# A change to a kernel

A Trainium2 kernel in raw Bass. Each change is traced through the code before it is run; then its result is given, and at the end why.

## The inputs

The reference program's inputs, by name, type and shape:

~~~text
L0_attn_x: float32 [8, 1024, 256]
L0_attn_w_attn: float32 [256, 768]
L0_attn_w_proj: float32 [256, 256]
L0_ffn_router_weight: float32 [64, 256]
L0_ffn_expert_bias: float32 [64]
L0_ffn_w1: float32 [64, 256, 128]
L0_ffn_w2: float32 [64, 128, 256]
L0_ffn_sw1: float32 [512, 256]
L0_ffn_sw2: float32 [256, 512]
L1_attn_W_qkv: float32 [256, 768]
L1_attn_b_qkv: float32 [768]
L1_attn_W_out: float32 [256, 256]
L1_attn_b_out: float32 [256]
L1_ffn_router_w: float32 [256, 8]
L1_ffn_router_bias: float32 []
L1_ffn_gate_w: float32 [8, 256, 128]
L1_ffn_up_w: float32 [8, 256, 128]
L1_ffn_down_w: float32 [8, 128, 256]
L1_ffn_s_gate_w: float32 [256, 512]
L1_ffn_s_up_w: float32 [256, 512]
L1_ffn_s_down_w: float32 [512, 256]
~~~

## The kernel

This version passes the check below. Parts that the changes do not touch are left out, as marked.

~~~python
import concourse.bass as bass
from concourse import mybir
from contextlib import ExitStack
fp32 = mybir.dt.float32
f32r = mybir.dt.float32r
bf16 = mybir.dt.bfloat16
u32 = mybir.dt.uint32
i32 = mybir.dt.int32
ALU = mybir.AluOpType
ACT = mybir.ActivationFunctionType
AX = mybir.AxisListType
B, T, C = 8, 1024, 256
N = B * T
NH, HD = 16, 16
P = 128
KC = C // P
BLK = 512
TPB = BLK // P
NBLK = N // BLK
GH = 4
NG = NH // GH
VW = HD + 1
# ... lines 23 to 26 left out
XW = C + E0
EPS = 1e-5
def take(eng, *pairs):
    for sem, n in pairs:
        eng.sem_inc(sem, -n)
class Phase:
    def __init__(self, nc, name):
        self.nc, self.name, self.ctx, self.sems = nc, name, ExitStack(), []
    def sb(self, name, shape, dt=fp32):
        return self.ctx.enter_context(self.nc.sbuf_tensor(f"{self.name}_{name}", shape, dt))
    def ps(self, name, shape, dt=fp32):
        return self.ctx.enter_context(self.nc.psum_tensor(f"{self.name}_{name}", shape, dt))
    def sem(self, name):
        self.sems.append(self.nc.alloc_semaphore(f"{self.name}_{name}"))
        return self.sems[-1]
    def __enter__(self):
        return self
    def __exit__(self, *a):
# ... lines 45 to 50 stand in the diff
        wh = ph.sb("wh", [P, KC, 3 * C], f32r)
        wl = ph.sb("wl", [P, KC, 3 * C], f32r)
        ident = ph.sb("ident", [P, P])
        mhalf = ph.sb("mhalf", [P, TPB])
        x = ph.sb("x", [P, 2, TPB, C])
        st = ph.sb("st", [P, TPB, 6])
        mv = ph.sb("mv", [P, TPB, 2])
# ... lines 58 to 92 stand in the diff
        v_v = v_d.rearrange("(b g j t p) c -> b j t p g c", b=B, g=NG, j=2, t=TPB, p=P)
        def rows(d):
            return d.rearrange("(b c p) (j t) -> b j p c t", b=B, p=P, j=2)
# ... lines 96 to 223 stand in the diff
    NPR = 4
    MBUF = 3
    SR = 4 * HD
# ... lines 227 to 242 left out
        consts = ph.sem("consts")
# ... lines 244 to 310 left out
                def load(g, j):
                    for name, dst, parts in (("qh", qs, (0, 1)), ("ql", qs, (2, 3)),
                                             ("kh", ks, (0, 2)), ("kl", ks, (1, 3))):
                        for r in parts:
                            e.dma_start(dst[r * HD:(r + 1) * HD, j].bitcast(fp32), src_rows[name][g]
                                        ).then_inc(stack_loaded[j], 16)
                    e.dma_start(vs[:, j], v_rows[g]).then_inc(stack_loaded[j], 16)
                    e.dma_start(maxima_row(j), zero[:]).then_inc(stack_loaded[j], 16)
# ... lines 319 to 522 left out
class Chain:
    def __init__(self, eng, sem):
        self.eng, self.sem, self.n = eng, sem, 0
    def __call__(self, ins):
        ins.then_inc(self.sem, 1)
        self.n += 1
        self.eng.wait_ge(self.sem, self.n)
    def settle(self):
        self(self.eng.drain())
    def close(self):
        if self.n:
            take(self.eng, (self.sem, self.n))
        self.n = 0
def identity(e, step, ident):
    step(e.memset(ident[:], 0.0))
    step(e.affine_select(out=ident[:], in_=ident[:], compare_op=ALU.not_equal, fill=1.0, base=0,
                         pattern=[[-1, ident.shape[0]]], channel_multiplier=1))
def split_weights(e, step, wf, wh, wl):
    step(e.tensor_copy(wh[:], wf[:]))
    step(e.tensor_tensor(wl[:], wf[:], wh[:].bitcast(fp32), ALU.subtract))
def parts3(ah, al, bh, bl):
    return ((ah, bh), (ah, bl), (al, bh))
def product(e, out, lhs, rhs, n_k, first=True, last=True, **kw):
    terms = [(a(k), b(k)) for k in range(n_k) for a, b in parts3(lhs[0], lhs[1], rhs[0], rhs[1])]
    for n, (a, b) in enumerate(terms):
        i = e.matmul(out, a, b, start=first and n == 0, stop=last and n == len(terms) - 1, **kw)
    return i
def variance(e, step, src, st, mv, ve, var_ready):
    for t in range(TPB):
        e.bn_stats(st[:, t], src[:, t])
    step.settle()
    for t in range(TPB):
        e.bn_aggr(mv[:, t], st[:, t])
    step.settle()
    e.tensor_scalar(ve[:], mv[:, :, 1], EPS, None, ALU.add).then_inc(var_ready, 1)
def scaling(e, mv, rs, nmr, rstd_ready, signal):
# ... lines 559 to 586 stand in the diff
        wf = ph.sb("wf", [P, KC, C + E])
        wh = ph.sb("wh", [P, KC, C + E], f32r)
        wl = ph.sb("wl", [P, KC, C + E], f32r)
        rbias = ph.sb("rbias", [P, NB])
        ident = ph.sb("ident", [P, P])
        mhalf = ph.sb("mhalf", [P, TPB])
# ... lines 593 to 599 left out
        st = ph.sb("st", [P, 2, TPB, 6])
        mv = ph.sb("mv", [P, 2, TPB, 2])
        ve = ph.sb("ve", [P, 2, TPB])
        rs = ph.sb("rs", [P, 2, TPB])
# ... lines 604 to 606 left out
        xn = ph.sb("xn", [P, 2, TPB, XW])
        xh = ph.sb("xh", [P, 2, KC, BLK], f32r)
        xl = ph.sb("xl", [P, 2, KC, BLK], f32r)
        sc = ph.sb("sc", [P, TPB, E])
        sb = ph.sb("sb", [P, TPB, E + 8 - K])
# ... lines 612 to 618 left out
        t_ps = ph.ps("t_ps", [P, KC, BLK])
# ... lines 620 to 630 left out
        w_loaded = ph.sem("w_loaded")
        pe_consts = ph.sem("pe_consts")
        pool_chain = ph.sem("pool_chain")
        dve_chain = ph.sem("dve_chain")
        o_loaded = [ph.sem(f"o_loaded{j}") for j in range(2)]
        x_loaded = [ph.sem(f"x_loaded{j}") for j in range(2)]
# ... lines 637 to 651 left out
        xn_ready = ph.sem("xn_ready")
        xn_turned = ph.sem("xn_turned")
        xh_ready = ph.sem("xh_ready")
        xl_ready = ph.sem("xl_ready")
# ... lines 656 to 672 left out
        with nc.Block() as block:
            @block.sync
            def _(e):
                def load_o(b, j):
# ... lines 677 to 686 stand in the diff
                        if layer == 0:
                            e.wait_ge(weights_ready, 1)
                            e.dma_start(tiles(xg_d[0:N])[d[0], d[1]], xn[:, d[1]]).then_inc(r_stored[d[1]], 16)
# ... lines 690 to 705 left out
                e.dma_start(rbias[:], rb_d.rearrange("(o n) -> o n", o=1).broadcast_to((P, NB))).then_inc(w_loaded, 16)
                if layer == 1:
                    e.dma_start(ybias[:], yb_d.rearrange("(o n) -> o n", o=1).broadcast_to((P, C))
                                ).then_inc(w_loaded, 16)
                for j in range(2):
# ... lines 711 to 728 stand in the diff
                identity(e, step, ident)
                step(e.memset(mhalf[:], -0.5))
                e.sem_inc(pe_consts, 1)
                step.close()
                def stages(a, b, c, d):
                    if c is not None:
                        e.wait_ge(xvar_ready, 1)
                        e.tensor_tensor(rs[:, 1], ve[:, 1], mhalf[:], ALU.pow).then_inc(xrstd_ready, 1)
                        take(e, (xvar_ready, 1))
                    if b is not None:
# ... lines 739 to 745 stand in the diff
                e.wait_ge(w_loaded, 48 if layer == 0 else 64)
                split_weights(e, step, wf, wh, wl)
# ... lines 748 to 812 left out
                def stages(a, b, c, d):
# ... lines 814 to 831 left out
                    if c is not None:
                        e.wait_ge(xh_ready, 1)
                        e.tensor_tensor(xl[:, c[1]], t_ps[:], xh[:, c[1]].bitcast(fp32), ALU.subtract
# ... lines 835 to 841 stand in the diff
                    e.sem_inc(x_stored[j], X_STORES)
                    e.sem_inc(r_stored[j], R_STORES)
                def stages(a, b, c, d):
# ... lines 845 to 874 left out
                    if c is not None:
                        e.wait_ge(xn_turned, 1)
                        e.activation(xh[:, c[1]], t_ps[:], ACT.Copy).then_inc(xh_ready, 1)
                        take(e, (xn_turned, 1))
                    if d is not None:
# ... lines 880 to 886 stand in the diff
            @block.tensor
            def _(e):
                e.wait_ge(pe_consts, 2)
# ... lines 890 to 896 left out
                def stages(a, b, c, d):
# ... lines 898 to 927 left out
                    if c is not None:
# ... lines 929 to 931 left out
                        take(e, (xn_ready, TPB))
                    if d is not None:
                        e.wait_ge(choice_ready, 1)
                        for t in range(TPB):
# ... lines 936 to 942 stand in the diff
    ROUNDS = CAP // 8
# ... lines 944 to 951 left out
        xh = ph.sb("xh", [P, 2, KC, BLK], f32r)
        xl = ph.sb("xl", [P, 2, KC, BLK], f32r)
# ... lines 954 to 964 left out
        ident = ph.sb("ident", [P, P])
# ... lines 966 to 968 left out
        w_loaded = ph.sem("w_loaded")
        w_split = ph.sem("w_split")
        pool_chain = ph.sem("pool_chain")
        dve_chain = ph.sem("dve_chain")
# ... lines 973 to 983 left out
        x_free = ph.sem("x_free")
# ... lines 985 to 990 left out
        stored = [ph.sem(f"stored{j}") for j in range(2)]
# ... lines 992 to 999 left out
                def load(b, j):
                    e.dma_start(xh[:, j].bitcast(fp32), turned(xh_d)[b, j]).then_inc(loaded[j], 16)
                    e.dma_start(xl[:, j].bitcast(fp32), turned(xl_d)[b, j]).then_inc(loaded[j], 16)
                def store(b, j):
                    e.wait_ge(out_ready, 1)
                    e.sem_inc(y_free, 1)
                    e.dma_start(acc0_v[b, j], out[:, j]).then_inc(stored[j], 16)
                    take(e, (out_ready, 1))
# ... lines 1008 to 1015 left out
                def blocks(first, last):
                    with e.Fori(first, last) as b:
                        reload(b, 0)
                        store(b - 1, 1)
                        reload(b, 1)
                        store(b, 0)
# ... lines 1022 to 1148 left out
def phase_experts(nc, slots, xg_d, w1_d, w2_d, acc0_d, acc1_d):
    PAIRS = E0 // 2
    SETS = 3
    NW = 2 * SETS
# ... lines 1153 to 1162 left out
        ident = ph.sb("ident", [P, P])
        t_ps = ph.ps("t_ps", [P, 2, BLK])
        h_ps = ph.ps("h_ps", [P, 2, BLK])
        y_ps = ph.ps("y_ps", [CAP, 2, BLK])
        pool_chain = ph.sem("pool_chain")
        ident_ready = ph.sem("ident_ready")
        w_loaded = [ph.sem(f"w_loaded{j}") for j in range(NW)]
# ... lines 1170 to 1172 left out
        xt_ready = ph.sem("xt_ready")
# ... lines 1174 to 1188 left out
                def load(expert, buf):
                    e.wait_ge(w_free, 1)
                    e.dma_start(w1[:, buf], w1_d.rearrange("e (k p) f -> e p k f", p=P)[expert]
                                ).then_inc(w_loaded[buf], 16)
                    e.dma_start(w2[:, buf], w2_d[expert]).then_inc(w_loaded[buf], 16)
                    take(e, (w_free, 1))
# ... lines 1195 to 1274 left out
def phase_linear_qkv(nc, x1_d, acc0_d, acc1_d, w_d, bqk_d, bv_d, x2_d, fq_d, fqh_d, fql_d, fkh_d, fkl_d, fkt_d, v_d):
    FE = 1e-4
    with Phase(nc, "lqk") as ph:
        wf = ph.sb("wf", [P, KC, 3 * C])
        wh = ph.sb("wh", [P, KC, 3 * C], f32r)
        wl = ph.sb("wl", [P, KC, 3 * C], f32r)
# ... lines 1281 to 1283 left out
        ident = ph.sb("ident", [P, P])
        mhalf = ph.sb("mhalf", [P, TPB])
# ... lines 1286 to 1290 left out
        st = ph.sb("st", [P, 2, TPB, 6])
        mv = ph.sb("mv", [P, 2, TPB, 2])
        ve = ph.sb("ve", [P, 2, TPB])
# ... lines 1294 to 1301 stand in the diff
        oh = ph.sb("oh", [P, 2, 4, BLK], f32r)
        ol = ph.sb("ol", [P, 2, 4, BLK], f32r)
        kt = ph.sb("kt", [P, 2, 2, TPB, P])
        vo = ph.sb("vo", [P, 2, TPB, NH, VW])
        t_ps = ph.ps("t_ps", [P, 2, BLK])
        qk = ph.ps("qk", [P, 4, BLK])
        vp = ph.ps("vp", [P, TPB, C])
        w_loaded = ph.sem("w_loaded")
        pe_consts = ph.sem("pe_consts")
        ones_ready = ph.sem("ones_ready")
        bias_ready = ph.sem("bias_ready")
        pool_chain = ph.sem("pool_chain")
        dve_chain = ph.sem("dve_chain")
        a_loaded = [ph.sem(f"a_loaded{j}") for j in range(2)]
        x_loaded = [ph.sem(f"x_loaded{j}") for j in range(2)]
# ... lines 1317 to 1325 left out
        xn_ready = ph.sem("xn_ready")
        xn_turned = ph.sem("xn_turned")
        xh_ready = ph.sem("xh_ready")
        xl_ready = ph.sem("xl_ready")
        qk_ready = ph.sem("qk_ready")
# ... lines 1331 to 1333 left out
        oh_ready = ph.sem("oh_ready")
        ol_ready = ph.sem("ol_ready")
# ... lines 1336 to 1338 left out
        v_ready = ph.sem("v_ready")
        vo_ready = ph.sem("vo_ready")
        x2_stored = [ph.sem(f"x2_stored{j}") for j in range(2)]
        stored = [ph.sem(f"stored{j}") for j in range(2)]
        STORES = 16 * (1 + 2 + 4 + 2)
# ... lines 1344 to 1348 left out
        v_v = v_d.rearrange("(b f j t p) c -> b j f p t c", b=B, f=2, j=2, t=TPB)
        with nc.Block() as block:
            @block.sync
            def _(e):
                def load(b, j):
                    e.dma_start(a0[:, j], tiles(acc0_d[0:N])[b, j]).then_inc(a_loaded[j], 16)
                    e.dma_start(a1[:, j], tiles(acc1_d[0:N])[b, j]).then_inc(a_loaded[j], 16)
                    e.dma_start(x1[:, j], tiles(x1_d)[b, j]).then_inc(x_loaded[j], 16)
                def stages(a, b, c):
                    if b is not None:
# ... lines 1359 to 1365 stand in the diff
                        j = c[1]
                        e.wait_ge(phi_ready, 4)
                        e.sem_inc(phi_relayed, 1)
                        e.dma_start(turned(fq_d)[c[0], j], phi[:, j, 0:2]).then_inc(stored[j], 16)
# ... lines 1370 to 1377 left out
                        for f in range(2):
                            e.dma_start(kt_v[c[0], j, f], kt[:, j, f]).then_inc(stored[j], 16)
                        take(e, (phi_ready, 4), (vo_ready, 1), (ol_ready, 4), (kt_ready, 1))
                e.dma_start(wf[:], w_d).then_inc(w_loaded, 16)
                e.dma_start(bqk[:], bqk_d).then_inc(w_loaded, 16)
# ... lines 1383 to 1389 stand in the diff
                identity(e, step, ident)
                step(e.memset(mhalf[:], -0.5))
                e.sem_inc(pe_consts, 1)
# ... lines 1393 to 1395 left out
                def stages(a, b, c):
                    if a is not None:
                        j = a[1]
                        e.wait_ge(a_loaded[j], 32)
                        e.tensor_tensor(a0[:, j], a0[:, j], a1[:, j], ALU.add).then_inc(sum_ready, 1)
                        take(e, (a_loaded[j], 32))
                    if b is not None:
                        e.wait_ge(xvar_ready, 1)
                        e.tensor_tensor(rs[:, 1], ve[:, 1], mhalf[:], ALU.pow).then_inc(xrstd_ready, 1)
                        take(e, (xvar_ready, 1))
                    if a is not None:
                        e.wait_ge(yvar_ready, 1)
                        e.tensor_tensor(rs[:, 0], ve[:, 0], mhalf[:], ALU.pow).then_inc(yrstd_ready, 1)
                        take(e, (yvar_ready, 1))
                    if c is not None:
                        j = c[1]
                        for k in range(4):
                            e.wait_ge(oh_ready, k + 1)
# ... lines 1414 to 1420 stand in the diff
                e.wait_ge(w_loaded, 48)
                step(e.tensor_scalar(wf[:, :, 0:C], wf[:, :, 0:C], HD ** -0.5, None, ALU.mult))
                step(e.tensor_scalar(bqk[:, 0:2], bqk[:, 0:2], HD ** -0.5, None, ALU.mult))
# ... lines 1424 to 1429 left out
                def stages(a, b, c):
# ... lines 1431 to 1446 left out
                    if c is not None:
# ... lines 1448 to 1454 left out
                        e.wait_ge(v_ready, 1)
                        e.tensor_tensor(vo[:, j, :, :, 0:HD], vp[:].rearrange("p t (h d) -> p t h d", d=HD),
                                        bv[:].rearrange("p (h d) -> p h d", d=HD).unsqueeze(1)
                                        .broadcast_to((P, TPB, NH, HD)), ALU.add).then_inc(vo_ready, 1)
# ... lines 1459 to 1468 stand in the diff
                for j in range(2):
                    e.sem_inc(x2_stored[j], 16)
                    e.sem_inc(stored[j], STORES)
# ... lines 1472 to 1479 left out
                def stages(a, b, c):
# ... lines 1481 to 1500 left out
                    if c is not None:
                        exponential(2)
                        high(c[1], 0)
                        exponential(3)
# ... lines 1505 to 1511 stand in the diff
                        high(c[1], 3)
                        e.wait_ge(k_turned, 1)
# ... lines 1514 to 1520 stand in the diff
            @block.tensor
            def _(e):
# ... lines 1523 to 1538 stand in the diff
                            e.wait_ge(xn_ready, t + 1)
                            for k in range(KC):
# ... lines 1541 to 1546 stand in the diff
                        e.wait_ge(phi_relayed, 1)
                        for f in range(2):
                            for t in range(TPB):
                                i = e.transpose(t_ps[:, f, t * P:(t + 1) * P],
# ... lines 1551 to 1557 stand in the diff
    with Phase(nc, "lin") as ph:
        qx = [ph.sb(f"qx{n}", [P, NBUF, F, T], f32r) for n in ("h", "l")]
        kk = [ph.sb(f"kk{n}", [P, NBUF, T], f32r) for n in ("h", "l")]
# ... lines 1561 to 1568 left out
        a_ps = ph.ps("a_ps", [P, 2, F // 2, P])
# ... lines 1570 to 1576 stand in the diff
        loaded = [ph.sem(f"loaded{j}") for j in range(NBUF)]
# ... lines 1578 to 1587 left out
        rows = {n: d.rearrange("(g p) t -> g p t", p=P) for n, d in
                (("fq", fq_d), ("fqh", fqh_d), ("fql", fql_d), ("fkh", fkh_d), ("fkl", fkl_d))}
        kt_rows = fkt_d.rearrange("(g k p) c -> g p k c", k=KB, p=P)
        v_rows = v_d.rearrange("(g k p) c -> g p k c", k=KB, p=P)
        o_rows = o_d.rearrange("(g s p) (h t) -> g h p s t", s=2, p=P, h=2)
# ... lines 1593 to 1603 stand in the diff
                    e.dma_start(kt[:, j], kt_rows[g]).then_inc(loaded[j], 16)
                    e.dma_start(vs[:, j], v_rows[g]).then_inc(loaded[j], 16)
                def outputs(g):
                    for h in range(2):
                        e.wait_ge(ot_ready, h + 1)
# ... lines 1609 to 1626 stand in the diff
                step(e.memset(own[:], 1.0))
                step(e.affine_select(out=own[:], in_=own[:], compare_op=ALU.is_ge, fill=0.0, base=0,
                                     pattern=[[-HD, F]], channel_multiplier=1))
# ... lines 1630 to 1644 stand in the diff
                    step(e.memset(state[:], 0.0))
# ... lines 1646 to 1707 left out
def phase_gated_ffn(nc, xh_d, xl_d, x3_d, wt_d, weights, out_d):
    NCH = E1 + SF1 // P
# ... lines 1710 to 1712 left out
        wh = [ph.sb(f"wh{n}", [P, KC, NCH * P], f32r) for n in ("g", "u", "d")]
        wl = [ph.sb(f"wl{n}", [P, KC, NCH * P], f32r) for n in ("g", "u", "d")]
        mhalf = ph.sb("mhalf", [P, TPB])
        xh = ph.sb("xh", [P, 2, KC, BLK], f32r)
        xl = ph.sb("xl", [P, 2, KC, BLK], f32r)
# ... lines 1718 to 1723 left out
        st = ph.sb("st", [P, TPB, 6])
        mv = ph.sb("mv", [P, TPB, 2])
        ve = ph.sb("ve", [P, TPB])
        rs = ph.sb("rs", [P, TPB])
# ... lines 1728 to 1735 left out
        dve_chain = ph.sem("dve_chain")
        pow_ready = ph.sem("pow_ready")
        x_loaded = [ph.sem(f"x_loaded{j}") for j in range(2)]
        w_loaded = [ph.sem(f"w_loaded{j}") for j in range(2)]
# ... lines 1740 to 1747 left out
        var_ready = ph.sem("var_ready")
        rstd_ready = ph.sem("rstd_ready")
# ... lines 1750 to 1752 left out
        stored = [ph.sem(f"stored{j}") for j in range(2)]
# ... lines 1754 to 1763 left out
                def load(b, j):
                    e.dma_start(xh[:, j].bitcast(fp32), turned(xh_d)[b, j]).then_inc(x_loaded[j], 16)
                    e.dma_start(xl[:, j].bitcast(fp32), turned(xl_d)[b, j]).then_inc(x_loaded[j], 16)
                    e.dma_start(wt[:, j], wt_rows[b, j].unsqueeze(0).broadcast_to((P, E1, BLK))
                                ).then_inc(w_loaded[j], 16)
                    e.dma_start(x3[:, j], tiles(x3_d)[b, j]).then_inc(w_loaded[j], 16)
                def store(b, j):
                    e.wait_ge(out_ready, 1)
                    e.dma_start(tiles(out_d)[b, j], yn[:, j]).then_inc(stored[j], 16)
                    take(e, (out_ready, 1))
# ... lines 1774 to 1922 left out
    rows = dram("expert_rows", N + DUMMY, XW)
# ... lines 1924 to 1985 left out
~~~

## The check

Each version is built for the chip and then run in the instruction-level simulator with its race detector on. The run must end, and the outputs must be finite and agree with the reference within bounds. A version can fail by a data race, a semaphore race, a deadlock, NaN or inf, wrong values, a read of memory that it has not written, or a refusal by the build. The simulator fills memory that was never written with NaN and refuses most reads of bytes that still belong to an earlier tile.

## Change 1, to the kernel above

~~~diff
--- before.py
+++ after.py
@@ -45,6 +45,19 @@
         self.nc.clear_and_free_semaphores(self.sems)
         self.nc.all_engine_barrier()
         return self.ctx.__exit__(*a)
+def pipeline(e, stages, depth, peeled=0):
+    start, last = depth // 2, 2 * B - 1
+    def blocks(n):
+        return [((n - s) // 2, (n - s) % 2) if 0 <= n - s <= last else None for s in range(depth)]
+    for n in range(2 * start):
+        stages(*blocks(n))
+    with e.Fori(start, B - peeled) as i:
+        for half in range(2):
+            stages(*((i - (s + 1 - half) // 2, (half - s) % 2) for s in range(depth)))
+    for n in range(2 * (B - peeled), last + depth):
+        stages(*blocks(n))
+def final(block):
+    return isinstance(block[0], int) and block[0] == B - 1
 def phase_qkv(nc, x_d, w_d, qh_d, ql_d, kh_d, kl_d, v_d):
     with Phase(nc, "qkv") as ph:
         wf = ph.sb("wf", [P, KC, 3 * C])
@@ -58,35 +71,34 @@
         ve = ph.sb("ve", [P, TPB])
         rs = ph.sb("rs", [P, TPB])
         xn = ph.sb("xn", [P, TPB, C])
-        xh = ph.sb("xh", [P, KC, BLK], f32r)
-        xl = ph.sb("xl", [P, KC, BLK], f32r)
+        xh = ph.sb("xh", [P, 2, KC, BLK], f32r)
+        xl = ph.sb("xl", [P, 2, KC, BLK], f32r)
         oh = ph.sb("oh", [P, 2, 4, BLK], f32r)
         ol = ph.sb("ol", [P, 2, 4, BLK], f32r)
         vo = ph.sb("vo", [P, 2, TPB, NH, VW])
-        tp = ph.ps("tp", [P, KC, BLK])
+        t_ps = ph.ps("t_ps", [P, KC, BLK])
         qk = ph.ps("qk", [P, 4, BLK])
-        vp = ph.ps("vp", [P, 2, 2, C])
+        vp = ph.ps("vp", [P, TPB, C])
         w_loaded = ph.sem("w_loaded")
-        w_chain = ph.sem("w_chain")
-        w_split = ph.sem("w_split")
-        consts = ph.sem("consts")
+        pe_consts = ph.sem("pe_consts")
+        ones_ready = ph.sem("ones_ready")
+        pool_chain = ph.sem("pool_chain")
+        dve_chain = ph.sem("dve_chain")
         x_loaded = [ph.sem(f"x_loaded{j}") for j in range(2)]
         x_free = ph.sem("x_free")
-        dve = ph.sem("dve")
         var_ready = ph.sem("var_ready")
         rstd_ready = ph.sem("rstd_ready")
         xn_ready = ph.sem("xn_ready")
-        xt_ready = ph.sem("xt_ready")
+        xn_turned = ph.sem("xn_turned")
         xh_ready = ph.sem("xh_ready")
-        xhl_ready = ph.sem("xhl_ready")
-        xhl_free = ph.sem("xhl_free")
+        xl_ready = ph.sem("xl_ready")
         qk_ready = ph.sem("qk_ready")
-        qkh_ready = ph.sem("qkh_ready")
-        qkl_ready = ph.sem("qkl_ready")
-        qk_free = ph.sem("qk_free")
+        oh_ready = ph.sem("oh_ready")
+        ol_ready = ph.sem("ol_ready")
         v_ready = ph.sem("v_ready")
-        v_out = ph.sem("v_out")
-        v_free = ph.sem("v_free")
+        vo_ready = ph.sem("vo_ready")
+        qk_read = ph.sem("qk_read")
+        v_read = ph.sem("v_read")
         stored = [ph.sem(f"stored{j}") for j in range(2)]
         STORES = 16 * (4 + TPB)
         x_v = x_d.rearrange("(b j t p) c -> b j p t c", j=2, t=TPB, p=P)
@@ -96,128 +108,131 @@
         with nc.Block() as block:
             @block.sync
             def _(e):
-                e.dma_start(wf[:], w_d).then_inc(w_loaded, 16)
                 def load(b, j):
                     e.dma_start(x[:, j], x_v[b, j]).then_inc(x_loaded[j], 16)
-                def store(b, j):
-                    for c in range(4):
-                        e.wait_ge(qkl_ready, c + 1)
-                        e.sem_inc(qk_free, 1)
-                    for d, s, c in ((qh_d, oh, 0), (kh_d, oh, 2), (ql_d, ol, 0), (kl_d, ol, 2)):
-                        e.dma_start(rows(d)[b, j], s[:, j, c:c + 2].bitcast(fp32)).then_inc(stored[j], 16)
-                    e.wait_ge(v_out, 2)
-                    e.sem_inc(v_free, 1)
-                    for t in range(TPB):
-                        e.dma_start(v_v[b, j, t], vo[:, j, t].rearrange("p (g h) d -> p g (h d)", g=NG)
-                                    ).then_inc(stored[j], 16)
-                    take(e, (qkl_ready, 4), (v_out, 2))
+                def stages(a, b):
+                    if a is not None and not final(a):
+                        e.wait_ge(x_free, 1)
+                        load(a[0] + 1, a[1])
+                        take(e, (x_free, 1))
+                    if b is not None:
+                        j = b[1]
+                        e.wait_ge(ol_ready, 4)
+                        for d, s, c in ((qh_d, oh, 0), (kh_d, oh, 2), (ql_d, ol, 0), (kl_d, ol, 2)):
+                            e.dma_start(rows(d)[b[0], j], s[:, j, c:c + 2].bitcast(fp32)).then_inc(stored[j], 16)
+                        e.sem_inc(qk_read, 1)
+                        e.wait_ge(vo_ready, 1)
+                        e.sem_inc(v_read, 1)
+                        for t in range(TPB):
+                            e.dma_start(v_v[b[0], j, t], vo[:, j, t].rearrange("p (g h) d -> p g (h d)", g=NG)
+                                        ).then_inc(stored[j], 16)
+                        take(e, (ol_ready, 4), (vo_ready, 1))
+                e.dma_start(wf[:], w_d).then_inc(w_loaded, 16)
                 for j in range(2):
                     load(0, j)
-                with e.Fori(0, B - 1) as b:
-                    for j in range(2):
-                        e.wait_ge(x_free, 1)
-                        load(b + 1, j)
-                        take(e, (x_free, 1))
-                        store(b, j)
-                for j in range(2):
-                    store(B - 1, j)
+                pipeline(e, stages, 2, peeled=1)
             @block.gpsimd
             def _(e):
-                e.memset(mhalf[:], -0.5)
-                e.memset(vo[:].rearrange("p j t h d -> p (j t h) d")[:, :, HD:VW], 1.0).then_inc(consts, 1)
-                e.memset(ident[:], 0.0).then_inc(consts, 1)
-                e.wait_ge(consts, 2)
-                e.affine_select(out=ident[:], in_=ident[:], compare_op=ALU.not_equal, fill=1.0, base=0,
-                                pattern=[[-1, P]], channel_multiplier=1).then_inc(w_split, 1)
-                with e.Fori(0, B):
-                    for j in range(2):
-                        e.wait_ge(var_ready, 1)
-                        e.tensor_tensor(rs[:], ve[:], mhalf[:], ALU.pow).then_inc(rstd_ready, 1)
-                        take(e, (var_ready, 1))
+                step = Chain(e, pool_chain)
+                identity(e, step, ident)
+                step(e.memset(mhalf[:], -0.5))
+                e.sem_inc(pe_consts, 1)
+                step(e.memset(vo[:].rearrange("p j t h d -> p (j t h) d")[:, :, HD:VW], 1.0))
+                e.sem_inc(ones_ready, 1)
+                step.close()
+                with e.Fori(0, 2 * B):
+                    e.wait_ge(var_ready, 1)
+                    e.tensor_tensor(rs[:], ve[:], mhalf[:], ALU.pow).then_inc(rstd_ready, 1)
+                    take(e, (var_ready, 1))
             @block.vector
             def _(e):
+                step = Chain(e, dve_chain)
                 e.wait_ge(w_loaded, 16)
-                e.tensor_scalar(wf[:, :, 0:C], wf[:, :, 0:C], HD ** -0.5, None, ALU.mult).then_inc(w_chain, 1)
-                e.wait_ge(w_chain, 1)
-                e.tensor_copy(wh[:], wf[:]).then_inc(w_chain, 1)
-                e.wait_ge(w_chain, 2)
-                e.tensor_tensor(wl[:], wf[:], wh[:].bitcast(fp32), ALU.subtract).then_inc(w_split, 1)
-                with e.Fori(0, B):
-                    for j in range(2):
+                step(e.tensor_scalar(wf[:, :, 0:C], wf[:, :, 0:C], HD ** -0.5, None, ALU.mult))
+                split_weights(e, step, wf, wh, wl)
+                e.sem_inc(pe_consts, 1)
+                step.close()
+                def stages(a, b):
+                    if a is not None:
+                        j = a[1]
                         e.wait_ge(x_loaded[j], 16)
-                        for t in range(TPB):
-                            e.bn_stats(st[:, t], x[:, j, t]).then_inc(dve, 1)
-                        for t in range(TPB):
-                            e.wait_ge(dve, t + 1)
-                            e.bn_aggr(mv[:, t], st[:, t]).then_inc(dve, 1)
-                        e.wait_ge(dve, 2 * TPB)
-                        e.tensor_scalar(ve[:], mv[:, :, 1], EPS, None, ALU.add).then_inc(var_ready, 1)
+                        variance(e, step, x[:, j], st, mv, ve, var_ready)
                         e.wait_ge(rstd_ready, 1)
                         for t in range(TPB):
                             e.tensor_scalar(xn[:, t], x[:, j, t], mv[:, t, 0:1], rs[:, t:t + 1],
                                             ALU.subtract, ALU.mult).then_inc(xn_ready, 1)
+                        take(e, (x_loaded[j], 16), (rstd_ready, 1))
+                    if b is not None:
+                        j = b[1]
+                        for c in range(4):
+                            e.wait_ge(oh_ready, c + 1)
+                            e.tensor_tensor(ol[:, j, c], qk[:, c], oh[:, j, c].bitcast(fp32),
+                                            ALU.subtract).then_inc(ol_ready, 1)
+                        take(e, (oh_ready, 4))
+                    if a is not None:
                         e.wait_ge(xh_ready, 1)
-                        e.sem_inc(x_free, 1)
-                        e.tensor_tensor(xl[:], tp[:], xh[:].bitcast(fp32), ALU.subtract).then_inc(xhl_ready, 1)
-                        for c in range(4):
-                            e.wait_ge(qkh_ready, c + 1)
-                            e.tensor_tensor(ol[:, j, c], qk[:, c], oh[:, j, c].bitcast(fp32),
-                                            ALU.subtract).then_inc(qkl_ready, 1)
-                        take(e, (dve, 2 * TPB), (rstd_ready, 1), (x_loaded[j], 16), (xh_ready, 1), (qkh_ready, 4))
+                        if not final(a):
+                            e.sem_inc(x_free, 1)
+                        e.tensor_tensor(xl[:, a[1]], t_ps[:], xh[:, a[1]].bitcast(fp32), ALU.subtract
+                                        ).then_inc(xl_ready, 1)
+                        take(e, (xh_ready, 1))
+                    step.close()
+                pipeline(e, stages, 2, peeled=1)
             @block.scalar
             def _(e):
-                e.sem_inc(stored[0], STORES)
-                e.sem_inc(stored[1], STORES)
-                e.sem_inc(xhl_free, 1)
-                e.wait_ge(consts, 1)
-                with e.Fori(0, B):
-                    for j in range(2):
-                        e.wait_ge(xt_ready, 1)
-                        e.wait_ge(xhl_free, 1)
-                        e.activation(xh[:], tp[:], ACT.Copy).then_inc(xh_ready, 1)
+                for j in range(2):
+                    e.sem_inc(stored[j], STORES)
+                e.wait_ge(ones_ready, 1)
+                def stages(a, b):
+                    if b is not None:
+                        j = b[1]
                         e.wait_ge(stored[j], STORES)
                         for c in range(4):
                             e.wait_ge(qk_ready, c + 1)
-                            e.activation(oh[:, j, c], qk[:, c], ACT.Copy).then_inc(qkh_ready, 1)
-                        for m in range(2):
-                            e.wait_ge(v_ready, m + 1)
-                            e.activation(vo[:, j, 2 * m:2 * m + 2, :, 0:HD],
-                                         vp[:, m].rearrange("p t (h d) -> p t h d", d=HD),
-                                         ACT.Copy).then_inc(v_out, 1)
-                        take(e, (xt_ready, 1), (xhl_free, 1), (stored[j], STORES), (qk_ready, 4), (v_ready, 2))
+                            e.activation(oh[:, j, c], qk[:, c], ACT.Copy).then_inc(oh_ready, 1)
+                    if a is not None:
+                        e.wait_ge(xn_turned, 1)
+                        e.activation(xh[:, a[1]], t_ps[:], ACT.Copy).then_inc(xh_ready, 1)
+                        take(e, (xn_turned, 1))
+                    if b is not None:
+                        e.wait_ge(v_ready, 1)
+                        e.activation(vo[:, j, :, :, 0:HD], vp[:].rearrange("p t (h d) -> p t h d", d=HD), ACT.Copy
+                                     ).then_inc(vo_ready, 1)
+                        take(e, (stored[j], STORES), (qk_ready, 4), (v_ready, 1))
+                pipeline(e, stages, 2)
                 for j in range(2):
                     e.wait_ge(stored[j], STORES)
             @block.tensor
             def _(e):
-                e.sem_inc(qk_free, 4)
-                e.sem_inc(v_free, 1)
-                e.wait_ge(w_split, 2)
-                with e.Fori(0, 2 * B):
-                    for t in range(TPB):
-                        e.wait_ge(xn_ready, t + 1)
-                        for k in range(KC):
-                            i = e.transpose(tp[:, k, t * P:(t + 1) * P], xn[:, t, k * P:(k + 1) * P], ident[:])
-                    i.then_inc(xt_ready, 1)
-                    e.wait_ge(xhl_ready, 1)
-                    for c in range(4):
-                        e.wait_ge(qk_free, c + 1)
-                        terms = [(wa, xa, k) for k in range(KC) for wa, xa in ((wh, xh), (wh, xl), (wl, xh))]
-                        for n, (wa, xa, k) in enumerate(terms):
-                            i = e.matmul(qk[:, c], wa[:, k, c * P:(c + 1) * P], xa[:, k],
-                                         start=n == 0, stop=n == len(terms) - 1)
-                        i.then_inc(qk_ready, 1)
-                    e.wait_ge(v_free, 1)
-                    for t in range(TPB):
-                        terms = [(xa, wa, k) for k in range(KC) for xa, wa in ((xh, wh), (xh, wl), (xl, wh))]
-                        for n, (xa, wa, k) in enumerate(terms):
-                            i = e.matmul(vp[:, t // 2, t % 2], xa[:, k, t * P:(t + 1) * P], wa[:, k, 2 * C:3 * C],
-                                         start=n == 0, stop=n == len(terms) - 1)
-                        if t == 1:
-                            i.then_inc(v_ready, 1)
-                        if t == TPB - 1:
-                            i.then_inc(xhl_free, 1)
-                            e.drain().then_inc(v_ready, 1)
-                    take(e, (xn_ready, TPB), (xhl_ready, 1), (qk_free, 4), (v_free, 1))
+                e.sem_inc(qk_read, 1)
+                e.sem_inc(v_read, 1)
+                e.wait_ge(pe_consts, 2)
+                def stages(a, b):
+                    if b is not None:
+                        j = b[1]
+                        e.wait_ge(xl_ready, 1)
+                        e.wait_ge(qk_read, 1)
+                        for c in range(4):
+                            cols = slice(c * P, (c + 1) * P)
+                            product(e, qk[:, c], (lambda k: wh[:, k, cols], lambda k: wl[:, k, cols]),
+                                    (lambda k: xh[:, j, k], lambda k: xl[:, j, k]), KC).then_inc(qk_ready, 1)
+                        take(e, (xl_ready, 1), (qk_read, 1))
+                    if a is not None:
+                        for t in range(TPB):
+                            e.wait_ge(xn_ready, t + 1)
+                            for k in range(KC):
+                                i = e.transpose(t_ps[:, k, t * P:(t + 1) * P], xn[:, t, k * P:(k + 1) * P], ident[:])
+                        i.then_inc(xn_turned, 1)
+                        take(e, (xn_ready, TPB))
+                    if b is not None:
+                        e.wait_ge(v_read, 1)
+                        for t in range(TPB):
+                            cols = slice(t * P, (t + 1) * P)
+                            i = product(e, vp[:, t], (lambda k: xh[:, j, k, cols], lambda k: xl[:, j, k, cols]),
+                                        (lambda k: wh[:, k, 2 * C:3 * C], lambda k: wl[:, k, 2 * C:3 * C]), KC)
+                        i.then_inc(v_ready, 1)
+                        take(e, (v_read, 1))
+                pipeline(e, stages, 2)
 def phase_softmax_attention(nc, qh_d, ql_d, kh_d, kl_d, v_d, o_d):
     G = B * NG
     NBUF = 3
@@ -559,28 +574,6 @@
     e.wait_ge(rstd_ready, 1)
     e.scalar_tensor_tensor(nmr[:], mv[:, :, 0], -1.0, rs[:], ALU.mult, ALU.mult).then_inc(signal, 1)
     take(e, (rstd_ready, 1))
-def pipeline(e, stages):
-    last = 2 * B - 1
-    def blocks(n):
-        return [((n - s) // 2, (n - s) % 2) if 0 <= n - s <= last else None for s in range(4)]
-    for n in (0, 1, 2, 3):
-        stages(*blocks(n))
-    with e.Fori(2, B) as i:
-        stages((i, 0), (i - 1, 1), (i - 1, 0), (i - 2, 1))
-        stages((i, 1), (i, 0), (i - 1, 1), (i - 1, 0))
-    for n in (last + 1, last + 2, last + 3):
-        stages(*blocks(n))
-def pipeline3(e, stages):
-    last = 2 * B - 1
-    def blocks(n):
-        return [((n - s) // 2, (n - s) % 2) if 0 <= n - s <= last else None for s in range(3)]
-    for n in (0, 1):
-        stages(*blocks(n))
-    with e.Fori(1, B - 1) as i:
-        stages((i, 0), (i - 1, 1), (i - 1, 0))
-        stages((i, 1), (i, 0), (i - 1, 1))
-    for n in range(last - 1, last + 3):
-        stages(*blocks(n))
 def phase_project_route(nc, layer, o_d, x_d, wp_d, rw_d, rb_d, yb_d, xo_d, xh_d, xl_d, xg_d, rt_d):
     E, K, NB = (E0, K0, E0) if layer == 0 else (E1, K1, 1)
     with Phase(nc, f"prj{layer}") as ph:
@@ -677,10 +670,10 @@
                     e.dma_start(o[:, j], o_rows[b, j]).then_inc(o_loaded[j], 16)
                 def load_x(b, j):
                     e.dma_start(x[:, j], tiles(x_d)[b, j]).then_inc(x_loaded[j], 16)
-                def stages(a, b, c, d, loads=True):
+                def stages(a, b, c, d):
                     if a is not None:
                         e.wait_ge(o_free, 1)
-                        if loads:
+                        if not final(a):
                             load_o(a[0] + 1, a[1])
                         take(e, (o_free, 1))
                     if d is not None:
@@ -711,18 +704,7 @@
                     load_o(0, j)
                 for j in range(2):
                     load_x(0, j)
-                stages((0, 0), None, None, None)
-                stages((0, 1), (0, 0), None, None)
-                stages((1, 0), (0, 1), (0, 0), None)
-                stages((1, 1), (1, 0), (0, 1), (0, 0))
-                with e.Fori(2, B - 1) as i:
-                    stages((i, 0), (i - 1, 1), (i - 1, 0), (i - 2, 1))
-                    stages((i, 1), (i, 0), (i - 1, 1), (i - 1, 0))
-                stages((B - 1, 0), (B - 2, 1), (B - 2, 0), (B - 3, 1), False)
-                stages((B - 1, 1), (B - 1, 0), (B - 2, 1), (B - 2, 0), False)
-                stages(None, (B - 1, 1), (B - 1, 0), (B - 2, 1))
-                stages(None, None, (B - 1, 1), (B - 1, 0))
-                stages(None, None, None, (B - 1, 1))
+                pipeline(e, stages, 4, peeled=1)
             @block.gpsimd
             def _(e):
                 step = Chain(e, pool_chain)
@@ -739,7 +721,7 @@
                         e.wait_ge(yvar_ready, 1)
                         e.tensor_tensor(rs[:, 0], ve[:, 0], mhalf[:], ALU.pow).then_inc(yrstd_ready, 1)
                         take(e, (yvar_ready, 1))
-                pipeline(e, stages)
+                pipeline(e, stages, 4)
             @block.vector
             def _(e):
                 step = Chain(e, dve_chain)
@@ -835,7 +817,7 @@
                                         ).then_inc(xl_ready, 1)
                         take(e, (xh_ready, 1))
                     step.close()
-                pipeline(e, stages)
+                pipeline(e, stages, 4)
             @block.scalar
             def _(e):
                 for j in range(2):
@@ -880,7 +862,7 @@
                         e.wait_ge(choice_turned, 1)
                         e.activation(rt[:, d[1]], r_ps[:], ACT.Copy).then_inc(rt_ready, 1)
                         take(e, (choice_turned, 1))
-                pipeline(e, stages)
+                pipeline(e, stages, 4)
                 for j in range(2):
                     e.wait_ge(x_stored[j], X_STORES)
                     e.wait_ge(r_stored[j], R_STORES)
@@ -936,7 +918,7 @@
                             i = e.transpose(r_ps[:, t * P:(t + 1) * P], mask[:, t], ident[:])
                         i.then_inc(choice_turned, 1)
                         take(e, (choice_ready, 1))
-                pipeline(e, stages)
+                pipeline(e, stages, 4)
 DUMMY = CAP
 def phase_shared_and_slots(nc, xh_d, xl_d, s1_d, s2_d, mt_d, acc0_d, acc1_d, xg_d, slots):
     HALF = N // 2
@@ -1294,8 +1276,8 @@
         rs = ph.sb("rs", [P, 2, TPB])
         nmr = ph.sb("nmr", [P, 2, TPB])
         xn = ph.sb("xn", [P, TPB, C])
-        xh = ph.sb("xh", [P, KC, BLK], f32r)
-        xl = ph.sb("xl", [P, KC, BLK], f32r)
+        xh = ph.sb("xh", [P, 2, KC, BLK], f32r)
+        xl = ph.sb("xl", [P, 2, KC, BLK], f32r)
         ex = ph.sb("ex", [P, 2, BLK])
         re = ph.sb("re", [P, 2, BLK])
         phi = ph.sb("phi", [P, 2, 4, BLK])
@@ -1359,7 +1341,7 @@
                         j = b[1]
                         e.wait_ge(inputs_used, 1)
                         e.dma_start(tiles(x2_d)[b[0], j], x2[:, j]).then_inc(x2_stored[j], 16)
-                        if not (isinstance(b[0], int) and b[0] == B - 1):
+                        if not final(b):
                             load(b[0] + 1, j)
                         take(e, (inputs_used, 1))
                     if c is not None:
@@ -1383,7 +1365,7 @@
                 e.dma_start(bv[:], bv_d.rearrange("(o n) -> o n", o=1).broadcast_to((P, C))).then_inc(w_loaded, 16)
                 for j in range(2):
                     load(0, j)
-                pipeline3(e, stages)
+                pipeline(e, stages, 3, peeled=1)
             @block.gpsimd
             def _(e):
                 step = Chain(e, pool_chain)
@@ -1414,7 +1396,7 @@
                             e.tensor_tensor(ol[:, j, k], phi[:, j, k], oh[:, j, k].bitcast(fp32), ALU.subtract
                                             ).then_inc(ol_ready, 1)
                         take(e, (oh_ready, 4))
-                pipeline3(e, stages)
+                pipeline(e, stages, 3)
             @block.vector
             def _(e):
                 step = Chain(e, dve_chain)
@@ -1459,10 +1441,11 @@
                         take(e, (exp_ready, 4), (v_ready, 1))
                     if b is not None:
                         e.wait_ge(xh_ready, 1)
-                        e.tensor_tensor(xl[:], t_ps[:], xh[:].bitcast(fp32), ALU.subtract).then_inc(xl_ready, 1)
+                        e.tensor_tensor(xl[:, b[1]], t_ps[:], xh[:, b[1]].bitcast(fp32), ALU.subtract
+                                        ).then_inc(xl_ready, 1)
                         take(e, (xh_ready, 1))
                     step.close()
-                pipeline3(e, stages)
+                pipeline(e, stages, 3)
             @block.scalar
             def _(e):
                 e.wait_ge(bias_ready, 1)
@@ -1505,7 +1488,7 @@
                         high(c[1], 1)
                     if b is not None:
                         e.wait_ge(xn_turned, 1)
-                        e.activation(xh[:], t_ps[:], ACT.Copy).then_inc(xh_ready, 1)
+                        e.activation(xh[:, b[1]], t_ps[:], ACT.Copy).then_inc(xh_ready, 1)
                         take(e, (xn_turned, 1))
                     if c is not None:
                         high(c[1], 2)
@@ -1514,7 +1497,7 @@
                         e.activation(kt[:, c[1]], t_ps[:].rearrange("p f (t c) -> p f t c", t=TPB), ACT.Copy
                                      ).then_inc(kt_ready, 1)
                         take(e, (qk_ready, 4), (phi_done, 4), (k_turned, 1))
-                pipeline3(e, stages)
+                pipeline(e, stages, 3)
                 for j in range(2):
                     e.wait_ge(x2_stored[j], 16)
                     e.wait_ge(stored[j], STORES)
@@ -1523,16 +1506,12 @@
                 e.wait_ge(pe_consts, 2)
                 def stages(a, b, c):
                     if c is not None:
+                        j = c[1]
                         e.wait_ge(xl_ready, 1)
                         for k in range(4):
                             cols = slice(k * P, (k + 1) * P)
                             product(e, qk[:, k], (lambda k: wh[:, k, cols], lambda k: wl[:, k, cols]),
-                                    (lambda k: xh[:, k], lambda k: xl[:, k]), KC).then_inc(qk_ready, 1)
-                        for t in range(TPB):
-                            cols = slice(t * P, (t + 1) * P)
-                            i = product(e, vp[:, t], (lambda k: xh[:, k, cols], lambda k: xl[:, k, cols]),
-                                        (lambda k: wh[:, k, 2 * C:3 * C], lambda k: wl[:, k, 2 * C:3 * C]), KC)
-                        i.then_inc(v_ready, 1)
+                                    (lambda k: xh[:, j, k], lambda k: xl[:, j, k]), KC).then_inc(qk_ready, 1)
                         take(e, (xl_ready, 1))
                     if b is not None:
                         for t in range(TPB):
@@ -1541,6 +1520,12 @@
                                 i = e.transpose(t_ps[:, k, t * P:(t + 1) * P], xn[:, t, k * P:(k + 1) * P], ident[:])
                         i.then_inc(xn_turned, 1)
                         take(e, (xn_ready, TPB))
+                    if c is not None:
+                        for t in range(TPB):
+                            cols = slice(t * P, (t + 1) * P)
+                            i = product(e, vp[:, t], (lambda k: xh[:, j, k, cols], lambda k: xl[:, j, k, cols]),
+                                        (lambda k: wh[:, k, 2 * C:3 * C], lambda k: wl[:, k, 2 * C:3 * C]), KC)
+                        i.then_inc(v_ready, 1)
                     if c is not None:
                         if b is not None:
                             e.wait_ge(xl_ready, 1)
@@ -1551,7 +1536,7 @@
                                                 phi[:, c[1], 2 + f, t * P:(t + 1) * P], ident[:])
                         i.then_inc(k_turned, 1)
                         take(e, (phi_relayed, 1))
-                pipeline3(e, stages)
+                pipeline(e, stages, 3)
 def phase_linear_attention(nc, fq_d, fqh_d, fql_d, fkh_d, fkl_d, fkt_d, v_d, o_d):
     G, F = 2 * B, 8
     NBUF = 2
@@ -1570,7 +1555,7 @@
         b_ps = ph.ps("b_ps", [P, 2, F // 2, P])
         o_ps = ph.ps("o_ps", [P, 2, BLK])
         s_ps = ph.ps("s_ps", [P, F, VW])
-        zeroed = ph.sem("zeroed")
+        zeroed = [ph.sem(f"zeroed{j}") for j in range(NBUF)]
         pool_chain = ph.sem("pool_chain")
         dve_chain = ph.sem("dve_chain")
         masks_ready = ph.sem("masks_ready")
@@ -1593,11 +1578,12 @@
         with nc.Block() as block:
             @block.sync
             def _(e):
-                def load(g, j):
+                def load_queries(g, j):
                     for dst, name in ((qx[0], "fqh"), (qx[1], "fql")):
                         for h in range(F):
                             e.dma_start(dst[h * HD:(h + 1) * HD, j, h].bitcast(fp32),
                                         rows[name][g, h * HD:(h + 1) * HD]).then_inc(loaded[j], 16)
+                def load(g, j):
                     e.dma_start(kk[0][:, j].bitcast(fp32), rows["fkh"][g]).then_inc(loaded[j], 16)
                     e.dma_start(kk[1][:, j].bitcast(fp32), rows["fkl"][g]).then_inc(loaded[j], 16)
                     e.dma_start(fq[:, j], rows["fq"][g]).then_inc(loaded[j], 16)
@@ -1609,18 +1595,24 @@
                         e.sem_inc(o_free, 1)
                         e.dma_start(o_rows[g, h], ot[:]).then_inc(ot_stored, 16)
                     take(e, (ot_ready, 2))
-                e.wait_ge(zeroed, 4)
+                load(0, 0)
                 for j in range(NBUF):
-                    load(j, j)
+                    e.wait_ge(zeroed[j], 2)
+                    load_queries(j, j)
+                    if j + 1 < NBUF:
+                        load(j + 1, j + 1)
                 with e.Fori(0, G // NBUF - 1) as i:
                     for j in range(NBUF):
                         outputs(NBUF * i + j)
+                        load_queries(NBUF * i + j + NBUF, j)
                         load(NBUF * i + j + NBUF, j)
                 outputs(G - 2)
                 outputs(G - 1)
             @block.gpsimd
             def _(e):
                 step = Chain(e, pool_chain)
+                step(e.memset(qx[1][:, 0].bitcast(fp32), 0.0))
+                e.sem_inc(zeroed[0], 1)
                 step(e.memset(tri[:], 1.0))
                 step(e.affine_select(out=tri[:], in_=tri[:], compare_op=ALU.is_ge, fill=0.0, base=0,
                                      pattern=[[1, P]], channel_multiplier=-1))
@@ -1630,15 +1622,14 @@
                 step(e.affine_select(out=own[:], in_=own[:], compare_op=ALU.is_ge, fill=0.0, base=HD - 1,
                                      pattern=[[HD, F]], channel_multiplier=-1))
                 e.sem_inc(masks_ready, 1)
-                for j in range(NBUF):
-                    step(e.memset(qx[1][:, j].bitcast(fp32), 0.0))
-                    e.sem_inc(zeroed, 1)
+                step(e.memset(qx[1][:, 1].bitcast(fp32), 0.0))
+                e.sem_inc(zeroed[1], 1)
             @block.vector
             def _(e):
                 step = Chain(e, dve_chain)
                 for j in range(NBUF):
                     step(e.memset(qx[0][:, j].bitcast(fp32), 0.0))
-                    e.sem_inc(zeroed, 1)
+                    e.sem_inc(zeroed[j], 1)
                 e.wait_ge(masks_ready, 1)
                 step.close()
                 with e.Fori(0, G):
~~~

### Trace

1. Hunks in order:
- New `pipeline(e, stages, depth, peeled)` and `final`, which replace `pipeline` and `pipeline3`.
- qkv: `xh`/`xl` doubled, `t_ps` and `vp` renamed or reshaped, new semaphores (`qk_read`, `v_read`, `oh_ready`, `ol_ready`, `vo_ready` and others), all five engine programs rewritten as a two-stage pipeline.
- prj: sync uses `final` and `peeled=1`; the other engines pass depth 4.
- lqk: `xh`/`xl` doubled, the v matmuls moved behind the x transposes, depth 3.
- lin: `zeroed` becomes a list, `load` is split, the pool memsets are reordered.

2. Index arithmetic of `pipeline`, with B=8 and last=15.
- Depth 2: n=0,1, then `Fori(1, 8)`. Half 0 gives (i,0),(i-1,1); half 1 gives (i,1),(i,0). The tail is n=16: None,(7,1).
- With `peeled=1` the loop is i=1..6 (n=2..13) and the tail is 14,15,16.
- Depth 3: n=0,1; i=1 half 0 gives (1,0),(0,1),(0,0), which is n=2. The tail is 16,17, or 14..17 peeled.
- Depth 4: n=0..3; i=2 half 0 gives (2,0),(1,1),(1,0),(0,1). The tail is 16..18, or 14..18 peeled.

Every block reaches each stage exactly once. `final` is true only for a Python int 7, and both users that need it in qkv, sync and vector, peel the last block.

3. qkv, x buffer. Vector raises `x_free` 14 times (n=0..13) and sync waits 14 times. Can a reload overwrite `x[:, j]` under a read? `x_free` follows `wait_ge(xh_ready, 1)`; that follows `xn_turned`, hence all four xn writes. `x_loaded[j]` is taken before `x_free`, so the new DMA's 16 arrives afterwards.

4. qkv, statistics. `settle` puts a drain and a wait between bn_stats, bn_aggr and the `ve` add. The pool reads `ve` after `var_ready`, and vector reads `rs` after `rstd_ready`. Next trip's `rs` write needs a `var_ready` that vector raises only after its previous xn work. `step.close()` ends each stage, so the chain count restarts at 0 in both halves of the loop. With a=None nothing was counted, and `close` skips the take.

5. qkv, `t_ps` and `xn`. PE stage n waits `xl_ready` for block n-1 before transposing block n. At that point scalar's xh read and vector's xl read of `t_ps` are both done, since vector waited `xh_ready`. `xn` is rewritten only after vector's previous `xh_ready` wait, which implies the transposes finished.

6. qkv, the `xh`/`xl` slots. Scalar writes `xh[:, n%2]` while PE may still be in v matmuls of block n-1, which sit in the other slot. Are the reads of block n-2 in the same slot over? They were issued in PE stage n-1, before stage n's transposes. The Trainium skill's tensor engine page says matmuls start and complete in program order, so `xn_turned` covers them.

7. qkv, `qk` and `vp`. Sync raises `qk_read` after `ol_ready` 4, and vector's ol reads follow `oh_ready`, so both readers of `qk` have finished. Scalar works on bank c+1 while vector is on bank c, so there is no bank collision. `v_read` follows `vo_ready`, so `vp` is free. PSUM: 2+4+2 = 8 banks. Two v groups share one 2 KiB bank, but they run one after another, so the second group's `start` clears only the bits of a finished group.

8. qkv, outputs and counters. Each block stores 4+4 DMAs × 16 = 128 = `STORES`. Scalar waits 128 before writing `oh[:, j]` and `vo[:, j]`; `ol` is written after `oh_ready`, so it inherits that wait. Could the next increments spoil a wait before a late `take`? Example: sync raises `qk_read` before taking `ol_ready`, so `ol_ready` may read 5 and then 1. Those increments follow the wait through `qk_read`, and sync's next wait comes after its take and still needs all four new ones. `stored`, `qk_ready` and `v_ready` behave likewise. The ones column of `vo` is covered by `ones_ready`, then `vo_ready`.

9. qkv, cycles. In stage n PE runs qk(n-1), transposes(n), v(n-1); scalar runs oh(n-1), xh(n), vo(n-1); vector runs xn(n), ol(n-1), xl(n). Sync stage n waits `x_free` from vector stage n, then ol and vo of n-1. PE needs `qk_read`/`v_read` of sync stage n-1 only, and scalar needs stores from sync stage n-2. No engine waits on something behind its own wait. At n=1 the seeds supply `qk_read`, `v_read` and `stored`.

10. qkv, operands. `ol` and `xl` have one PSUM input and one SBUF input. The pool touches SBUF only. The vo copy reads 1024 fp32 in two banks, as the xh copy does. SBUF grows by 8 KiB to roughly 90 KiB.

11. prj sync. n=14,15 still wait `o_free` and skip the load, which equals the removed `loads=False` calls.

12. lqk, moved v matmuls. Vector waits `v_ready` before its `xh_ready` wait and xl; is there a cycle? PE issues transposes, then v, and only then waits the next `xl_ready`. Scalar's xh wait on `xn_turned` needs no v. The transposes need `xn_ready`, whose writers are left out, as are the scalar and vector lines ahead of `c`. The printed rest of both stages, after those omitted lines, holds no xn write, so it does not place xn behind `v_ready`.

13. lqk, hazards. xh(n-1) is written while v(n-2) reads the other slot. `vp` reuse in stage n+1 follows `xl_ready`, which vector raises after vo in program order. `take(xl_ready)` sits before the transposes, so the later `wait_ge(xl_ready, 1)` can be met only by the new block's xl.

14. lin. `zeroed[0]` gets one from pool and one from vector; `zeroed[1]` the same; sync waits 2 of each before `load_queries`. The early `load(0, 0)` touches only kk, fq, kt and vs, which no printed memset writes. `loaded[j]` still totals 16+5 DMAs, 336. Its consumers are left out. The masks do not depend on sync, so vector's `masks_ready` wait is met.

15. Weighing: no trip showed an unordered access, an unbalanced count or a cycle. The riskiest new access is scalar's `xh[:, a[1]]` write against earlier matmul reads, closed by `e.wait_ge(xn_turned, 1)` with PE completion order and two slots. The left-out lqk and lin lines carry the remaining doubt. The forecast is a pass.

Verdict before the run: it passes the check (chance of passing: 87 in 100).

### Result

The version passed the check.

## Why change 1 passed

A near version failed with a semaphore race:

~~~text
SemaphoreRace: Pool (I-8171) increments semaphore 100:lin_zeroed from 2 to 3 and is not ordered after SP (I-7942)'s wait for it >= 2, which can be met by DVE (I-8176) (incremented it to 2) and also by this update: on hardware the wait may pass after either.
~~~

From that version to this one:

~~~diff
--- before.py
+++ after.py
@@ -1556,5 +1556,5 @@
         o_ps = ph.ps("o_ps", [P, 2, BLK])
         s_ps = ph.ps("s_ps", [P, F, VW])
-        zeroed = ph.sem("zeroed")
+        zeroed = [ph.sem(f"zeroed{j}") for j in range(NBUF)]
         pool_chain = ph.sem("pool_chain")
         dve_chain = ph.sem("dve_chain")
@@ -1598,5 +1598,5 @@
                 load(0, 0)
                 for j in range(NBUF):
-                    e.wait_ge(zeroed, 2 * (j + 1))
+                    e.wait_ge(zeroed[j], 2)
                     load_queries(j, j)
                     if j + 1 < NBUF:
@@ -1613,5 +1613,5 @@
                 step = Chain(e, pool_chain)
                 step(e.memset(qx[1][:, 0].bitcast(fp32), 0.0))
-                e.sem_inc(zeroed, 1)
+                e.sem_inc(zeroed[0], 1)
                 step(e.memset(tri[:], 1.0))
                 step(e.affine_select(out=tri[:], in_=tri[:], compare_op=ALU.is_ge, fill=0.0, base=0,
@@ -1624,5 +1624,5 @@
                 e.sem_inc(masks_ready, 1)
                 step(e.memset(qx[1][:, 1].bitcast(fp32), 0.0))
-                e.sem_inc(zeroed, 1)
+                e.sem_inc(zeroed[1], 1)
             @block.vector
             def _(e):
@@ -1630,5 +1630,5 @@
                 for j in range(NBUF):
                     step(e.memset(qx[0][:, j].bitcast(fp32), 0.0))
-                    e.sem_inc(zeroed, 1)
+                    e.sem_inc(zeroed[j], 1)
                 e.wait_ge(masks_ready, 1)
                 step.close()
~~~

The easiest place to break was the hand-over of the zeroed query tiles in `phase_linear_attention`. This change starts loading slot 0 before slot 1 is cleared, so sync now waits twice instead of once for 4.

Two engines raise the count: the pool after each `qx[1]` memset, vector after each `qx[0]` memset. On one shared semaphore, `wait_ge(zeroed, 2 * (j + 1))` at j=0 asks for 2. Vector's two increments alone can give 2, while the pool's clear of `qx[1][:, 0]` is still unfinished. The near version's message shows the conflict: DVE brings the count to 2, a Pool update takes it from 2 to 3, and SP's wait for 2 is not ordered with that update. Which of the two pool increments this is, the message does not say.

With `zeroed = [ph.sem(f"zeroed{j}") for j in range(NBUF)]` each semaphore gets exactly one increment from each engine, and `e.wait_ge(zeroed[j], 2)` needs both. Each increment follows a `step(...)` that waits for its memset.

The rule comes from the message: a wait must not be one that different combinations of the increments can meet; an increment that the wait does not count is safe when it is ordered after the wait or after the increments that the wait counts. The kernel before the change was protected by `e.wait_ge(zeroed, 4)`, which needed all four.

The trace in hindsight. The forecast was right. Step 14 decided it: one increment from the pool and one from vector on each `zeroed[j]`, with sync waiting for 2. It counts correctly, though it does not say why a shared count would fail. Recounted: `loaded[j]` gets 16 + 5 = 21 DMAs, 336; the qkv stores are 4 + 4 = 8 DMAs, 128; `x_free` is raised 14 times. Step 1 is wrong on one point: the pool's qkv program became a plain `e.Fori(0, 2 * B)` loop, not a two-stage pipeline; no later step rests on it. Steps 12 and 14 leave doubts on unprinted lines (the writers of `xn`, the consumers of `loaded`); the pass settles these for the simulator. Step 6 takes its completion order from the Trainium skill, and the pass agrees with it in the simulator; a chip was not run.

To carry over. When one wait for a full count is split into earlier waits for part of it, check whether increments from several engines can reach the smaller count in different combinations; a semaphore per slot, waited to its full total, closes this.
